# A change to a kernel

A Trainium2 kernel in raw Bass. Each change is traced through the code before it is run; then its result is given, and at the end why.

## The inputs

The reference program's inputs, by name, type and shape:

~~~text
L0_attn_x: float32 [2, 1024, 256]
L0_attn_Wqk: float32 [256, 256]
L0_attn_bqk: float32 [256]
L0_attn_Wv: float32 [256, 256]
L0_attn_bv: float32 [256]
L0_attn_Wu: float32 [256, 256]
L0_attn_bu: float32 [256]
L0_attn_Wo: float32 [256, 256]
L0_attn_bo: float32 [256]
L0_attn_ln_g: float32 [256]
L0_attn_ln_b: float32 [256]
L0_ffn_gate_w: float32 [8, 256]
L0_ffn_w1: float32 [8, 512, 256]
L0_ffn_w2: float32 [8, 256, 512]
L0_ffn_w3: float32 [8, 512, 256]
~~~

## The kernel

This version passes the check below. Parts that the changes do not touch are left out, as marked.

~~~python
import math
from contextlib import ExitStack
import concourse.bass as bass
from concourse import mybir
F32 = mybir.dt.float32
F16 = mybir.dt.float16
I32 = mybir.dt.int32
ALU = mybir.AluOpType
ACT = mybir.ActivationFunctionType
AX = mybir.AxisListType
P = 128
D = 256
KD = D // P
TOKENS = 2048
BATCHES = 2
TT = TOKENS // P
TB = TT // BATCHES
NP = TT // 2
HD = 16
E = 8
I = 512
IC = I // P
TOPK = 2
ST = TOPK * TOKENS // P + E - 1
PADS = ST - TOPK * TOKENS // P
WCOLS = 2 * KD * I + IC * D
W1, W3, W2 = 0, KD * I, 2 * KD * I
ROW = D + 2
AC = E + 4 * D
GATE, WU, WQ, WO = 0, E, E + D, E + 3 * D
SCALE = 64.0
K_SCALE = SCALE
V_SCALE = 2.0 * SCALE
KV_SCALE = 1.0 / K_SCALE
# ... lines 35 to 41 stand in the diff
    with ctx:
        def sb(name, shape, dt=F32):
            return ctx.enter_context(nc.sbuf_tensor(name, shape, dt))
        def psum(name):
            return ctx.enter_context(nc.psum_tensor(name, [P, 512], F32))
        def sem(name):
            return ctx.enter_context(nc.semaphore(name))
        def view(base, start, shape, dt=F32):
            n = 1
            for s in shape:
                n *= s
            words = n if dt != F16 else n // 2
            v = base[:, start:start + words]
            if dt != F32:
                v = v.bitcast(dt)
            if len(shape) == 2:
                v = v.rearrange("p (a b) -> p a b", b=shape[1])
            if len(shape) == 3:
                v = v.rearrange("p (a b c) -> p a b c", b=shape[1], c=shape[2])
            return v
        regions = sb("regions", [P, (E + 2) * WCOLS])
        w16 = regions[:, 0:E * WCOLS].bitcast(F16).rearrange("p (e h c) -> p e h c", e=E, h=2)
        attn32 = view(regions, 9 * WCOLS, [KD * AC])
        wa16 = sb("wa16", [P, 2, KD * AC], F16)
        area = sb("area", [P, TT * D])
        xrow = sb("xrow", [P, TT, ROW])
        xT = sb("xT", [P, TT, 2 * KD, P], F16)
        uT = xT[:, :, :, :].rearrange("p t c i -> p (t c i)").bitcast(F32)
        kT = sb("kT", [P, TT, 2 * KD, P], F16)
        xn32 = kT[:, :, :, :].rearrange("p t c i -> p (t c i)").bitcast(F32).rearrange("p (t d) -> p t d", d=D)
# ... lines 72 to 83 left out
        before = sb("before", [P, E, E])
        step128 = sb("step128", [P, TT])
        tile_no = sb("tile_no", [P, ST])
        pad_no = sb("pad_no", [P, PADS])
        stats = sb("stats", [P, TT, 6])
        mv = sb("mv", [P, TT, 2])
        rstd = sb("rstd", [P, TT])
        m16 = sb("m16", [P, TT, E], F16)
        slot = sb("slot", [P, TOPK, TT], I32)
        gap_in = sb("gap_in", [P, TT])
        gate2 = sb("gate2", [P, TT])
        warm = sb("warm", [P, 1])
        padslot = sb("padslot", [P, PADS], I32)
        tile_expert = sb("tile_expert", [P, ST], I32)
# ... lines 98 to 101 left out
        shift = sb("shift", [P, TT])
        kv32 = [view(area, 512 * r, [2 * D]) for r in range(CH)]
        krow = view(area, 2048, [CH, 2 * D], F16)
        n32 = view(area, 512, [2, D])
        n16 = view(area, 1024, [2, 2 * D], F16)
        yT = view(area, 1536, [KD, 2 * P])
        z32 = view(area, 2048, [KD * 2 * P])
        z16 = view(area, 2560, [2, KD * 2 * P], F16)
        fin = view(area, 3072, [2, D])
        stats2 = view(area, 3584, [2, 6])
        mv2 = view(area, 3600, [2, 2])
        rstd2 = view(area, 3608, [2])
        stage = regions[:, E * WCOLS:(E + 2) * WCOLS]
        xg = [view(stage, 256 * r, [2 * KD, P], F16) for r in range(4)]
        meta = [view(stage, 1024 + 4 * r, [2]) for r in range(4)]
        s32 = [view(stage, 1040 + 512 * r, [I]) for r in range(2)]
        h32 = [view(stage, 2064 + 512 * r, [I]) for r in range(2)]
        h16 = [view(stage, 3088 + 512 * r, [2, I], F16) for r in range(2)]
        ysb = [view(stage, 4112 + 256 * r, [D]) for r in range(2)]
        hT = [view(stage, 4624 + 512 * r, [2 * IC, P], F16) for r in range(2)]
        bank = [psum(f"bank{i}") for i in range(8)]
        ps_gate, ps_route = bank[0], bank[1]
        ps_qv, ps_kv = bank[2:4] + bank[6:8], bank[4:6]
        ps_x, ps_u = ps_qv, bank[0:2]
        ps_a, ps_b = bank[0:2], bank[2:4]
        ps_y = bank[4:6]
# ... lines 128 to 134 stand in the diff
        pool_const = sem("pool_const")
        consts_ready = sem("consts_ready")
        log_scale_set = sem("log_scale_set")
        qv_bias_loaded = sem("qv_bias_loaded")
        bias_hi = sem("bias_hi")
        bias_scaled = sem("bias_scaled")
        bias_lo = sem("bias_lo")
        warm_done = sem("warm_done")
        attn_hi = sem("attn_hi")
        attn_lo = sem("attn_lo")
# ... lines 145 to 150 stand in the diff
        mv_done = sem("mv_done")
        rstd_done = sem("rstd_done")
# ... lines 153 to 158 stand in the diff
        scores_done = sem("scores_done")
        route_step = sem("route_step")
        gap_ready = sem("gap_ready")
        gexp_ready = sem("gexp_ready")
        mask_ready = sem("mask_ready")
        ranks_done = sem("ranks_done")
        gate_ready = sem("gate_ready")
        slot_ready = sem("slot_ready")
        scattered1 = [sem(f"scattered1_{g}") for g in range(TT // CH)]
        pads_scattered = sem("pads_scattered")
        gate2_placed = sem("gate2_placed")
# ... lines 170 to 172 left out
        exps_ready = sem("exps_ready")
        kv32_ready = sem("kv32_ready")
# ... lines 175 to 216 left out
            eng.wait_ge(semaphore, value)
            eng.sem_inc(held, 1)
        x_tiles = x.rearrange("(t p) d -> p t d", p=P)
        out_pairs = out[0:TOKENS, :].rearrange("(i j p) d -> p i j d", j=2, p=P)
        slot_tiles = slots.rearrange("(s p) c -> p s c", p=P)
        slots16 = slots.bitcast(F16).rearrange("(s p) c -> s p c", p=P)
        xrow16 = xrow[:, :, 0:D].bitcast(F16)
        def loops(make):
            make(0, 0)
            return [(1, NP // BATCHES, 0), (NP // BATCHES, NP, 1)]
        block = ctx.enter_context(nc.Block())
# ... lines 228 to 235 stand in the diff
            def load_expert(e):
                sp.dma_start(regions[:, (e + 2) * WCOLS:(e + 3) * WCOLS], wexp[e]).then_inc(raw_loaded[e], 16)
            for e in range(E - 1):
                load_expert(e)
            sp.wait_ge(attn_lo, 1 + KD)
            load_expert(E - 1)
            def transpose_k(g):
                sp.wait_ge(kl_ready, CH * (g + 1))
                sp.dma_start_transpose(kT[:, CH * g:CH * (g + 1), :, :].rearrange("p t c i -> p (t c) i"),
                                       krow[:, :, :].rearrange("p t d -> p (t d)")).then_inc(kT_done, 16)
            transpose_k(0)
            sp.dma_start(out[0:TOKENS, :], x).then_inc(base_written, 16)
            sp.wait_ge(consts_ready, 1)
            sp.dma_start(out[TOKENS:TOKENS + P, :], padrow[:, 0:D]).then_inc(base_written, 16)
            transpose_k(1)
            transpose_k(2)
            for g in range(TT // CH):
                sp.wait_ge(scattered1[g], 16 * CH)
            sp.wait_ge(pads_scattered, 16 * PADS)
            sp.wait_ge(scattered2, 16 * TT)
            sp.wait_ge(w_lo, E - 2)
            def load_x(t, r, first=False):
                if not first:
                    hold(sp, b_done, t - 3)
                sp.dma_start_transpose(
                    xg[r], slots16[bass.ds(t, 1), :, 0:2 * D].rearrange("a p c -> (a p) c")
                ).then_inc(xg_loaded[r], 16)
            def slot_step(t, r, first=False, more=True):
                r2 = r % 2
                hold(sp, hl_ready, t + 1)
                if not (first and r < 2):
                    hold(sp, y_done, t - 1)
                sp.dma_start_transpose(hT[r2], h16[r2][:, :, :].rearrange("p h i -> p (h i)")
                                       ).then_inc(hT_done[r2], 16)
                if more:
                    load_x(t + 3, (r + 3) % 4, first and r == 0)
                if not first:
                    hold(sp, y_added, 16 * (t - 3))
                sp.dma_start(meta[r], slot_tiles[:, bass.ds(t, 1), D:ROW].rearrange("p a c -> p (a c)")
# ... lines 275 to 281 left out
            with sp.Fori(1, NP) as i:
                for r in range(4):
                    slot_step(4 * i + r, r)
            for t in range(4 * NP, ST):
                slot_step(t, t % 4, more=t + 3 < ST)
            sp.wait_ge(y_added, 16 * ST)
            sp.wait_ge(fin_added, 16 * NP)
        @block.gpsimd
        def _(pool):
# ... lines 291 to 294 left out
            g.memset(before[:], 1.0).then_inc(pool_const, 1)
            g.memset(padrow[:], 0.0).then_inc(pool_const, 1)
            g.memset(ones[:], 1.0).then_inc(pool_const, 1)
            g.iota(rev[:], pattern=[[-1, E]], base=E, channel_multiplier=0,
                   allow_small_or_imprecise_dtypes=True).then_inc(pool_const, 1)
            g.iota(step128[:], pattern=[[P, TT]], base=0, channel_multiplier=0,
                   allow_small_or_imprecise_dtypes=True).then_inc(pool_const, 1)
            g.iota(tile_no[:], pattern=[[1, ST]], base=0, channel_multiplier=0,
                   allow_small_or_imprecise_dtypes=True).then_inc(pool_const, 1)
            g.iota(pad_no[:], pattern=[[P, PADS]], base=0, channel_multiplier=1,
                   allow_small_or_imprecise_dtypes=True).then_inc(pool_const, 1)
            g.iota(xrow[:, :, D:D + 1].bitcast(I32), pattern=[[P, TT], [0, 1]], base=0,
                   channel_multiplier=1).then_inc(pool_const, 1)
            g.iota(row_no[:], pattern=[[0, 1]], base=0, channel_multiplier=1,
                   allow_small_or_imprecise_dtypes=True).then_inc(pool_const, 1)
            pool.wait_ge(pool_const, 12)
            g.affine_select(out=ident[:], in_=ident[:], compare_op=ALU.not_equal, fill=1.0, base=0,
                            pattern=[[-1, P]], channel_multiplier=1).then_inc(pool_const, 1)
            g.affine_select(out=strict[:], in_=strict[:], compare_op=ALU.is_gt, fill=0.0, base=0,
                            pattern=[[1, P]], channel_multiplier=-1).then_inc(pool_const, 1)
            g.affine_select(out=before[:], in_=before[:], compare_op=ALU.is_gt, fill=0.0, base=0,
                            pattern=[[1, E], [-1, E]], channel_multiplier=0).then_inc(pool_const, 1)
            blocks = kv_mask[:, :].rearrange("p (g d) -> p g d", d=HD)
            g.affine_select(out=blocks, in_=blocks, compare_op=ALU.is_ge, fill=0.0, base=0,
                            pattern=[[-HD, P // HD], [0, HD]], channel_multiplier=1).then_inc(pool_const, 1)
            g.iota(padrow[:, D:D + 1].bitcast(I32), pattern=[[0, 1]], base=TOKENS,
                   channel_multiplier=1).then_inc(pool_const, 1)
            pool.wait_ge(pool_const, 17)
            g.affine_select(out=blocks, in_=blocks, compare_op=ALU.is_ge, fill=0.0, base=HD - 1,
                            pattern=[[HD, P // HD], [0, HD]], channel_multiplier=-1).then_inc(consts_ready, 1)
            pool.wait_ge(qv_bias_loaded, 16)
            g.tensor_scalar(qv_bias[:, 0:D], qv_bias[:, 0:D], SCALE, SCALE, ALU.mult, ALU.add
# ... lines 327 to 333 stand in the diff
            pool.wait_ge(bias_hi, 1)
# ... lines 335 to 349 stand in the diff
            pool.wait_ge(slot_ready, 2)
            for c in range(PADS):
                scatter(padslot[:, c:c + 1], padrow[:]).then_inc(pads_scattered, 16)
            for c in range(TT // CH):
                pool.wait_ge(scattered1[c], 16 * CH)
                g.tensor_copy(xrow[:, CH * c:CH * (c + 1), D + 1:D + 2],
                              gate2[:, CH * c:CH * (c + 1)].unsqueeze(2)).then_inc(gate2_placed, 1)
                pool.wait_ge(gate2_placed, c + 1)
                for t in range(CH * c, CH * (c + 1)):
                    scatter(slot[:, 1, t:t + 1], xrow[:, t, :]).then_inc(scattered2, 16)
            def add_expert(t, r, r2):
                hold(pool, y_ready, t + 1)
                g.indirect_dma_start(out, bass.IndirectOffsetOnAxis(ap=meta[r][:, 0:1].bitcast(I32), axis=0),
                                     ysb[r2], None, compute_op=ALU.add).then_inc(y_added, 16)
                pool.wait_ge(y_added, 16 * (t + 1))
            def add_attention(p):
                hold(pool, fin_ready, p + 1)
                g.dma_start(out_pairs[:, bass.ds(p, 1), :, :].rearrange("p a j d -> p (a j) d"), fin,
                            accum_op=ALU.add).then_inc(fin_added, 16)
# ... lines 369 to 377 left out
            for t in range(4 * NP, ST):
                add_expert(t, t % 4, t % 2)
        @block.scalar
        def _(act):
            a = nc.scalar
            act.wait_ge(log_scale_set, 1)
            a.activation(warm[:], log_scale[:], ACT.Exp).then_inc(warm_done, 1)
            act.wait_ge(bias_scaled, 2)
            a.activation(qv_bias16[:], qv_bias[:], ACT.Copy).then_inc(bias_hi, 1)
            def x_hi(t):
                act.wait_ge(xn_ready, t + 1)
                a.activation(xrow16[:, t, 0:D], xn32[:, t, :], ACT.Copy).then_inc(xh_ready, 1)
            def xT_out(t):
# ... lines 391 to 397 stand in the diff
            act.wait_ge(attn_loaded, 16)
            a.activation(wa16[:, 0, :], attn32, ACT.Copy, scale=SCALE).then_inc(attn_hi, 1)
# ... lines 400 to 410 stand in the diff
                act.wait_ge(raw_loaded[e], 16)
# ... lines 412 to 420 stand in the diff
            def exps(i, first=False, tiles=range(CH)):
                for r in tiles:
                    t = CH * i + r
                    act.wait_ge(qv_done, t + 1)
                    if not first:
                        act.wait_ge(kl_ready, t + 1 - CH)
                        act.wait_ge(kv_mm, t + 1 - CH)
                    a.activation(kv32[r][:, 0:D], ps_qv[r][:, 0:D], ACT.Exp, bias=log_scale[:, 0:1],
                                 scale=1.0 / SCALE).then_inc(exps_ready, 1)
                    a.activation(kv32[r][:, D:2 * D], ps_qv[r][:, D:2 * D], ACT.Tanh, scale=0.5 / SCALE
                                 ).then_inc(exps_ready, 1)
            def halves(i, first=False):
                if not first:
                    act.wait_ge(kT_done, 16 * i)
                for r in range(CH):
                    t = CH * i + r
                    act.wait_ge(kv32_ready, 2 * (t + 1))
                    a.activation(krow[:, r, 0:D], kv32[r][:, 0:D], ACT.Copy, bias=-SCALE
                                 ).then_inc(kh_ready, 1)
                    a.activation(kv32[r][:, 0:D], kv32[r][:, 0:D], ACT.Copy, bias=-SCALE
                                 ).then_inc(kh_ready, 1)
            def kv_halves(b):
                act.wait_ge(kvm_ready, 2 * (b + 1))
                a.activation(kv16[:, b, 0, :], kvm[:, :, :].rearrange("p c d -> p (c d)"), ACT.Copy
                             ).then_inc(kv_hi, 1)
            def u_out(p):
                act.wait_ge(u_done, p + 1)
                if p == 0:
                    act.wait_ge(bias_loaded, 32)
                for c in range(KD):
                    a.activation(uT[:, (p * KD + c) * 2 * P:(p * KD + c + 1) * 2 * P],
# ... lines 452 to 469 stand in the diff
            halves(2)
            kv_halves(0)
# ... lines 472 to 484 stand in the diff
                act.wait_ge(a_done, t + 1)
                wait(act, h_ready, t - 1)
                a.activation(s32[r2], ps_a[r2][:], ACT.Silu, scale=1.0 / SCALE).then_inc(s_ready, 1)
            def h_hi(t, r2, visit2):
                act.wait_ge(h_ready, t + 1)
                wait(act, hT_done[r2], 16 * visit2)
                a.activation(h16[r2][:, 0, :], h32[r2], ACT.Copy).then_inc(hh_ready, 1)
            def y_out(t, r, r2, visit):
                act.wait_ge(y_done, t + 1)
                act.wait_ge(meta_loaded[r], 16 * (visit + 1))
                wait(act, y_added, 16 * (t - 1))
                a.activation(ysb[r2], ps_y[r2][:, 0:D], ACT.Copy, scale=meta[r][:, 1:2]
                             ).then_inc(y_ready, 1)
            def u_gates(p):
                pair = uT[:, bass.ds(p * KD * 2 * P, KD * 2 * P)]
                if isinstance(p, int) and p == 0:
                    act.wait_ge(uT_ready, KD * NP)
                a.activation(pair, pair, ACT.Silu).then_inc(gates_ready, 1)
            def n_hi(p):
                act.wait_ge(n_ready, 2 * (p + 1))
                wait(act, nT_done, p)
                a.activation(n16[:, :, 0:D], n32, ACT.Copy).then_inc(nh_ready, 1)
            def y_norm(p):
                act.wait_ge(nT_done, p + 1)
                wait(act, z_ready, p)
                for c in range(KD):
                    a.activation(yT[:, c, :], ps_c0[:, c * 2 * P:(c + 1) * 2 * P], ACT.Identity,
                                 bias=par[:, 2, c:c + 1], scale=par[:, 1, c:c + 1]).then_inc(yT_ready, 1)
            def z_hi(p):
                act.wait_ge(z_ready, p + 1)
                wait(act, f_done, p)
                a.activation(z16[:, 0, :], z32, ACT.Copy).then_inc(zh_ready, 1)
# ... lines 517 to 541 left out
            for t in range(4 * NP, ST):
# ... lines 543 to 545 left out
            for t in range(ST - 2, ST):
                y_out(t, t % 4, t % 2, t // 4)
        @block.vector
        def _(dve):
            v = nc.vector
            v.memset(log_scale[:], math.log(SCALE) - 1.0).then_inc(log_scale_set, 1)
            def rsqrt(y, var, ve, sq, eps, done, call):
                n = [RSQRT_OPS * call]
                def link(instruction):
                    n[0] = n[0] + 1
                    instruction.then_inc(done, 1)
                    dve.wait_ge(done, n[0])
                link(v.tensor_scalar(ve, var, eps, None, ALU.add))
                link(v.tensor_scalar(y.bitcast(I32), ve.bitcast(I32), -0.5, float(0x5f3759df),
                                     ALU.mult, ALU.add))
                for _ in range(NEWTON):
                    link(v.tensor_tensor(sq, y, y, ALU.mult))
                    link(v.scalar_tensor_tensor(sq, sq, -0.5, ve, ALU.mult, ALU.mult))
# ... lines 564 to 569 stand in the diff
                    v.bn_aggr(mv[:, t, :], stats[:, t, :]).then_inc(mv_done, 1)
                dve.wait_ge(mv_done, t0 + n)
                rsqrt(rstd[:, t0:t0 + n], mv[:, t0:t0 + n, 1:2].rearrange("p t a -> p (t a)"),
                      newton[:, 0, t0:t0 + n], newton[:, 1, t0:t0 + n], EPS, rstd_done, call)
                v.scalar_tensor_tensor(shift[:, t0:t0 + n], mv[:, t0:t0 + n, 0:1].rearrange("p t a -> p (t a)"),
                                       -1.0, rstd[:, t0:t0 + n], ALU.mult, ALU.mult).then_inc(shift_ready, 1)
            def rows(t0, n):
                for t in range(t0, t0 + n):
                    v.tensor_scalar(xn32[:, t, :], area[:, t * D:(t + 1) * D], rstd[:, t:t + 1], shift[:, t:t + 1],
                                    ALU.mult, ALU.add).then_inc(xn_ready, 1)
            def attn_part(chunks, c0, c1):
                def cols(u):
# ... lines 582 to 609 stand in the diff
                    n *= s
# ... lines 611 to 627 stand in the diff
            padf = tmp([PADS, E])
            padn = tmp([PADS])
            def per_tile(u):
                return u.unsqueeze(2).broadcast_to([P, TT, E])
            def per_expert(u):
                return u.unsqueeze(1).broadcast_to([P, TT, E])
            dve.wait_ge(consts_ready, 1)
            dve.wait_ge(scores_done, TT)
            sc = ps_gate[:, 0:TT * E].rearrange("p (t e) -> p t e", e=E)
            chain(v.tensor_reduce(first, sc, AX.X, ALU.max))
            chain(v.tensor_tensor(hit1, sc, per_tile(first), ALU.is_equal))
            chain(v.tensor_tensor(pick, hit1, per_expert(rev[:]), ALU.mult))
            chain(v.tensor_reduce(i1, pick, AX.X, ALU.max))
            chain(v.tensor_tensor(hit1, per_expert(rev[:]), per_tile(i1), ALU.is_equal))
            chain(v.scalar_tensor_tensor(sc2, hit1, -BIG, sc, ALU.mult, ALU.add))
            chain(v.tensor_reduce(second, sc2, AX.X, ALU.max))
            v.tensor_tensor(gap_in[:], second, first, ALU.subtract).then_inc(gap_ready, 1)
            chain(v.tensor_tensor(hit2, sc2, per_tile(second), ALU.is_equal))
            chain(v.tensor_tensor(pick, hit2, per_expert(rev[:]), ALU.mult))
# ... lines 647 to 652 stand in the diff
                                  step128[:].unsqueeze(1).broadcast_to([P, E, TT]), ALU.is_gt))
            chain(v.tensor_reduce(tiles, over, AX.X, ALU.add))
            chain(v.tensor_tensor(sums, before[:], tiles.unsqueeze(1).broadcast_to([P, E, E]), ALU.mult))
            chain(v.tensor_reduce(base, sums, AX.X, ALU.add))
            chain(v.scalar_tensor_tensor(dest, per_expert(base), float(P),
                                         ps_route[:, 0:TT * E].rearrange("p (t e) -> p t e", e=E),
                                         ALU.mult, ALU.add))
            chain(v.tensor_tensor(part, hits, dest.rearrange("p t e -> p (t e)").unsqueeze(1).broadcast_to(
                [P, TOPK, TT * E]), ALU.mult))
# ... lines 662 to 693 stand in the diff
                    dve.wait_ge(kh_ready, 2 * (t + 1))
                    v.tensor_tensor(krow[:, r, D:2 * D], kv32[r][:, 0:D], krow[:, r, 0:D],
                                    ALU.subtract).then_inc(kl_ready, 1)
            def kv_blocks(b):
                dve.wait_ge(kv_mm, TB * (b + 1))
                if b > 0:
                    dve.wait_ge(kv_ready, b)
                for c in range(KD):
                    v.tensor_tensor(kvm[:, c, :], ps_kv[c][:, 0:P], kv_mask[:], ALU.mult
                                    ).then_inc(kvm_ready, 1)
            def kv_lo(b):
# ... lines 705 to 711 stand in the diff
            kv_maps(1)
            expert_lo(3)
            k_lo(1)
            expert_lo(4)
            kv_maps(2)
            kv_blocks(0)
            expert_lo(5)
            k_lo(2)
            kv_lo(0)
            expert_lo(6)
            kv_maps(3)
# ... lines 723 to 726 left out
            def h_mul(t, r2):
# ... lines 728 to 730 left out
                v.scalar_tensor_tensor(h32[r2], ps_b[r2][:], 1.0 / SCALE, s32[r2],
                                       ALU.mult, ALU.mult).then_inc(h_ready, 1)
            def h_lo(t, r2):
                dve.wait_ge(hh_ready, t + 1)
                v.tensor_tensor(h16[r2][:, 1, :], h32[r2], h16[r2][:, 0, :], ALU.subtract
                                ).then_inc(hl_ready, 1)
            def center(p):
# ... lines 738 to 746 left out
                for j in range(2):
                    v.tensor_scalar(n32[:, j, :], ps_c1[:, j * D:(j + 1) * D], mv2[:, j, 0:1],
                                    rstd2[:, j:j + 1], ALU.subtract, ALU.mult).then_inc(n_ready, 1)
            def n_lo(p):
                dve.wait_ge(nh_ready, p + 1)
                v.tensor_tensor(n16[:, :, D:2 * D], n32, n16[:, :, 0:D], ALU.subtract
                                ).then_inc(nl_ready, 1)
            def z_mul(p):
                dve.wait_ge(yT_ready, 2 * (p + 1))
                dve.wait_ge(gates_ready, p + 1)
                v.tensor_tensor(z32, yT[:, :, :].rearrange("p c t -> p (c t)"),
                                uT[:, bass.ds(p * KD * 2 * P, KD * 2 * P)], ALU.mult).then_inc(z_ready, 1)
            def z_lo(p):
                dve.wait_ge(zh_ready, p + 1)
                v.tensor_tensor(z16[:, 1, :], z32, z16[:, 0, :], ALU.subtract).then_inc(zl_ready, 1)
            def finish(p):
                dve.wait_ge(f_done, p + 1)
                wait(dve, fin_added, 16 * p)
                v.scalar_tensor_tensor(fin, ps_c1[:, :].rearrange("p (j d) -> p j d", d=D), 1.0 / SCALE,
                                       o_bias[:].unsqueeze(1).broadcast_to([P, 2, D]),
                                       ALU.mult, ALU.add).then_inc(fin_ready, 1)
# ... lines 768 to 781 left out
                finish(p)
            dve.wait_ge(w_lo, E - 1)
            dve.wait_ge(kT_done, 16 * (TT // CH))
            for lo, hi, b in loops(step):
                with dve.Fori(lo, hi) as p:
                    step(p, b)
            for t in range(4 * NP, ST):
                h_mul(t, t % 2)
                h_lo(t, t % 2)
        @block.tensor
        def _(pe):
# ... lines 793 to 799 stand in the diff
                    last = mm(ps_x[t % CH][:, c * P:(c + 1) * P], xrow16[:, t, c * P:(c + 1) * P], ident[:],
# ... lines 801 to 810 stand in the diff
                    for n, (w, d) in enumerate(PASSES):
                        last = mm(ps_gate[:, t * E:(t + 1) * E], xT[:, t, KD * d + k, :],
                                  wa16[:, w, k * AC + GATE:k * AC + GATE + E],
                                  start=(k == 0 and n == 0), stop=(k == KD - 1 and n == 2))
                last.then_inc(scores_done, 1)
            pe.wait_ge(consts_ready, 1)
            for t in range(TT):
                turn_x(t)
                if t == CH + 2:
                    pe.wait_ge(attn_lo, 1)
                if t >= CH + 2:
# ... lines 822 to 824 left out
            def qv(t):
                r = t % CH
                wait(pe, kv32_ready, 2 * (t + 1 - CH))
                mm(ps_qv[r][:], ones[0:2, :], qv_bias16[:], start=True, stop=False)
                for k in range(KD):
                    for n, (w, d) in enumerate(PASSES):
                        last = mm(ps_qv[r][:], xT[:, t, KD * d + k, :],
                                  wa16[:, w, k * AC + WQ:k * AC + WQ + 2 * D],
# ... lines 833 to 847 left out
            def kv(t):
# ... lines 849 to 851 left out
                pe.wait_ge(kv32_ready, 2 * (t + 1))
                if t == TB:
                    pe.wait_ge(kvm_ready, KD)
                for c in range(KD):
                    last = mm(ps_kv[c][:, 0:P], kv32[r][:, c * P:(c + 1) * P],
                              kv32[r][:, D + c * P:D + (c + 1) * P], start=start, stop=stop,
# ... lines 858 to 860 left out
                qv(t)
            def u_proj(p):
                if p == 0:
                    pe.wait_ge(slot_ready, 3)
                if p >= 2:
                    pe.wait_ge(uT_ready, 2 * (p - 1))
                for c in range(KD):
                    for k in range(KD):
                        at = k * AC + WU + c * P
                        for n, (w, d) in enumerate(PASSES):
                            last = mm(ps_u[p % 2][:, c * 2 * P:(c + 1) * 2 * P].rearrange("p (j i) -> p j i", j=2),
# ... lines 872 to 884 stand in the diff
                e = expert_of(t)
                pe.wait_ge(xg_loaded[r], 16 * (visit + 1))
                for bank_, col, done, taken in ((ps_a[r2], W1, a_done, s_ready), (ps_b[r2], W3, b_done, h_ready)):
                    wait(pe, taken, t - 1)
                    for k in range(KD):
                        at = col + k * I
                        for n, (w, d) in enumerate(PASSES):
                            last = mm(bank_[:], xg[r][:, KD * d + k, :],
                                      w16[:, bass.ds(e, 1), w, at:at + I].rearrange("p a c -> p (a c)"),
                                      start=(k == 0 and n == 0), stop=(k == KD - 1 and n == 2))
                    last.then_inc(done, 1)
            def down(t, r2, visit2):
# ... lines 897 to 899 left out
                for c in range(IC):
                    at = W2 + c * D
                    for n, (w, d) in enumerate(PASSES):
                        last = mm(ps_y[r2][:, 0:D], hT[r2][:, IC * d + c, :],
                                  w16[:, bass.ds(e, 1), w, at:at + D].rearrange("p a c -> p (a c)"),
# ... lines 905 to 926 left out
            def project(p):
                pe.wait_ge(zl_ready, p + 1)
                for j in range(2):
                    for c in range(KD):
                        at = c * AC + WO
                        for n, (w, d) in enumerate(PASSES):
                            last = mm(ps_c1[:, j * D:(j + 1) * D],
                                      z16[:, d, c * 2 * P + j * P:c * 2 * P + (j + 1) * P],
                                      wa16[:, w, at:at + D],
                                      start=(c == 0 and n == 0), stop=(c == KD - 1 and n == 2))
                last.then_inc(f_done, 1)
            def step(p, b):
# ... lines 939 to 947 left out
                hidden(t + 1, 1, 1, p)
                if rest:
                    down(t - 1, 1, 2 * p - 1)
                hidden(t + 2, 2, 0, p)
                down(t, 0, 2 * p)
                if rest:
                    turn(p)
                hidden(t + 3, 3, 1, p)
                if not rest:
                    turn(p)
# ... lines 958 to 964 stand in the diff
                with pe.Fori(lo, hi) as p:
                    step(p, b)
            for t in range(4 * NP, ST):
                hidden(t, t % 4, t % 2, t // 4)
                down(t - 2, t % 2, (t - 2) // 2)
            for t in range(ST - 2, ST):
                down(t, t % 2, t // 2)
def kernel(**inputs):
    import numpy as np
    import concourse.bacc as bacc
    from concourse.bass_utils import run_bass_kernel_spmd
# ... lines 976 to 979 left out
    rows = [get("ffn_gate_w").T, get("attn_Wu"), get("attn_Wqk"), get("attn_Wv"), get("attn_Wo")]
    wattn = np.concatenate(rows, axis=1).reshape(KD, P, AC).transpose(1, 0, 2).reshape(P, KD * AC)
# ... lines 982 to 998 left out
~~~

## The check

Each version is built for the chip and then run in the instruction-level simulator with its race detector on. The run must end, and the outputs must be finite and agree with the reference within bounds. A version can fail by a data race, a semaphore race, a deadlock, NaN or inf, wrong values, a read of memory that it has not written, or a refusal by the build. The simulator fills memory that was never written with NaN and refuses most reads of bytes that still belong to an earlier tile.

## Change 1, to the kernel above

~~~diff
--- before.py
+++ after.py
@@ -35,7 +35,13 @@
 EPS = 1e-5
 BIG = 1e30
 CH = 4
+XM = CH + (TT - CH) // 2
+DVE_TURNED = (5, 9, 13)
+DVE_LO = 13
+POOL_COLS = W2
 NEWTON = 3
+ROUTE_WORDS = 3 * TT * E + 2 * TOPK * TT * E + 6 * TT + TOPK * TT + E * TT + 5 * E + E * E \
+    + ST * (E - 1) + ST + PADS * E + PADS
 RSQRT_OPS = 2 + 3 * NEWTON
 def build(nc, x, wattn, wexp, params, bias_rows, out):
     ctx = ExitStack()
@@ -128,7 +134,8 @@
         ps_c0, ps_c1 = bank[6], bank[7]
         slots = nc.dram_tensor("slots", [ST * P, ROW], F32, kind="Internal").ap()
         x_first = sem("x_first")
-        x_rest = sem("x_rest")
+        x_mid = sem("x_mid")
+        x_last = sem("x_last")
         attn_loaded = sem("attn_loaded")
         bias_loaded = sem("bias_loaded")
         raw_loaded = [sem(f"raw_loaded{e}") for e in range(E)]
@@ -145,6 +152,7 @@
         w_hi = sem("w_hi")
         w_scaled = sem("w_scaled")
         w_lo_pool = sem("w_lo_pool")
+        w_lo_0 = sem("w_lo_0")
         w_lo = sem("w_lo")
         shift_ready = sem("shift_ready")
         st_done = sem("st_done")
@@ -153,6 +161,7 @@
         xn_ready = sem("xn_ready")
         xh_ready = sem("xh_ready")
         xl_ready = sem("xl_ready")
+        xl_dve = sem("xl_dve")
         x_turned = sem("x_turned")
         xT_act = sem("xT_act")
         xT_dve = sem("xT_dve")
@@ -228,8 +237,9 @@
         @block.sync
         def _(sp):
             sp.dma_start(view(area, 0, [CH, D]), x_tiles[:, 0:CH, :]).then_inc(x_first, 16)
+            sp.dma_start(view(area, CH * D, [XM - CH, D]), x_tiles[:, CH:XM, :]).then_inc(x_mid, 16)
+            sp.dma_start(view(area, XM * D, [TT - XM, D]), x_tiles[:, XM:TT, :]).then_inc(x_last, 16)
             sp.dma_start(qv_bias[:], bias_rows[0:2 * D].partition_broadcast(2)).then_inc(qv_bias_loaded, 16)
-            sp.dma_start(view(area, CH * D, [TT - CH, D]), x_tiles[:, CH:TT, :]).then_inc(x_rest, 16)
             sp.dma_start(attn32, wattn).then_inc(attn_loaded, 16)
             sp.dma_start(par[:], params).then_inc(bias_loaded, 16)
             sp.dma_start(o_bias[:], bias_rows[2 * D:3 * D].partition_broadcast(P)).then_inc(bias_loaded, 16)
@@ -327,7 +337,7 @@
                             ).then_inc(bias_scaled, 1)
             g.tensor_scalar(qv_bias[:, D:2 * D], qv_bias[:, D:2 * D], SCALE, None, ALU.mult
                             ).then_inc(bias_scaled, 1)
-            for t in range(TT):
+            for t in range(DVE_LO):
                 pool.wait_ge(xh_ready, t + 1)
                 g.tensor_tensor(xrow16[:, t, D:2 * D], xn32[:, t, :], xrow16[:, t, 0:D],
                                 ALU.subtract).then_inc(xl_ready, 1)
@@ -335,15 +345,14 @@
             g.tensor_scalar(qv_bias32[:], qv_bias16[:], row_no[:, 0:1], None, ALU.mult).then_inc(bias_lo, 1)
             pool.wait_ge(bias_lo, 1)
             g.tensor_tensor(qv_bias16[:], qv_bias[:], qv_bias32[:], ALU.subtract).then_inc(bias_lo, 1)
-            for n in range(2):
-                part = slice(n * WCOLS // 2, (n + 1) * WCOLS // 2)
-                pool.wait_ge(w_scaled, n + 1)
-                g.tensor_tensor(w16[:, 0, 1, part], regions[:, 2 * WCOLS:3 * WCOLS][:, part],
-                                w16[:, 0, 0, part], ALU.subtract).then_inc(w_lo_pool, 1)
+            pool.wait_ge(w_scaled, 1)
+            g.tensor_tensor(w16[:, 0, 1, 0:POOL_COLS], regions[:, 2 * WCOLS:2 * WCOLS + POOL_COLS],
+                            w16[:, 0, 0, 0:POOL_COLS], ALU.subtract).then_inc(w_lo_pool, 1)
             def scatter(index, row):
                 return g.indirect_dma_start(slots, bass.IndirectOffsetOnAxis(ap=index, axis=0), row, None)
             pool.wait_ge(slot_ready, 1)
-            pool.wait_ge(xl_ready, TT)
+            pool.wait_ge(xl_ready, DVE_LO)
+            pool.wait_ge(xl_dve, TT - DVE_LO)
             pool.wait_ge(gate_ready, 2)
             for t in range(TT):
                 scatter(slot[:, 0, t:t + 1], xrow[:, t, :]).then_inc(scattered1[t // CH], 16)
@@ -391,7 +400,10 @@
                 act.wait_ge(x_turned, t + 1)
                 a.activation(xT[:, t, :, :].rearrange("p c i -> p (c i)"), ps_x[t % CH][:],
                              ACT.Copy).then_inc(xT_act, 1)
+            act.wait_ge(shift_ready, 1)
             for t in range(CH):
+                a.activation(xn32[:, t, :], view(area, t * D, [D]), ACT.Identity, bias=shift[:, t:t + 1],
+                             scale=rstd[:, t:t + 1]).then_inc(xn_ready, 1)
                 x_hi(t)
             for t in range(CH):
                 xT_out(t)
@@ -400,11 +412,12 @@
             x_hi(CH)
             x_hi(CH + 1)
             x_hi(CH + 2)
-            for t in range(CH, TT, 2):
-                for more in (t + 3, t + 4):
+            for t in range(CH, TT):
+                for more in (2 * t - 1, 2 * t):
                     if more < TT:
                         x_hi(more)
-                xT_out(t)
+                if t not in DVE_TURNED:
+                    xT_out(t)
             def raw(e):
                 return regions[:, (e + 2) * WCOLS:(e + 3) * WCOLS]
             def hi(e):
@@ -412,9 +425,8 @@
                 a.activation(w16[:, e, 0, :], raw(e), ACT.Copy, scale=SCALE).then_inc(w_hi, 1)
             hi(0)
             act.wait_ge(w_hi, 1)
-            for n in range(2):
-                part = raw(0)[:, n * WCOLS // 2:(n + 1) * WCOLS // 2]
-                a.activation(part, part, ACT.Copy, scale=SCALE).then_inc(w_scaled, 1)
+            part = raw(0)[:, 0:POOL_COLS]
+            a.activation(part, part, ACT.Copy, scale=SCALE).then_inc(w_scaled, 1)
             act.wait_ge(gap_ready, 1)
             a.activation(gate2[:], gap_in[:], ACT.Exp, scale=1.0 / SCALE).then_inc(gexp_ready, 1)
             hi(1)
@@ -452,18 +464,21 @@
                                  ps_u[p % 2][:, c * 2 * P:(c + 1) * 2 * P], ACT.Identity,
                                  bias=par[:, 0, c:c + 1], scale=1.0 / SCALE).then_inc(uT_ready, 1)
             exps(0, first=True, tiles=range(CH - 1))
-            act.wait_ge(w_lo_pool, 2)
+            act.wait_ge(w_lo_pool, 1)
+            act.wait_ge(w_lo_0, 1)
             hi(2)
             exps(0, first=True, tiles=range(CH - 1, CH))
             halves(0, first=True)
+            u_out(0)
+            u_out(1)
             act.wait_ge(w_lo, 1)
             hi(3)
             exps(1)
             act.wait_ge(w_lo, 2)
             hi(4)
             halves(1)
-            u_out(0)
-            u_out(1)
+            u_out(2)
+            u_out(3)
             act.wait_ge(w_lo, 3)
             hi(5)
             exps(2)
@@ -472,13 +487,13 @@
             act.wait_ge(w_lo, 4)
             hi(6)
             exps(3)
-            u_out(2)
-            u_out(3)
+            u_out(4)
+            u_out(5)
             act.wait_ge(w_lo, 5)
             hi(7)
             halves(3)
-            for p in range(NP // 2, NP):
-                u_out(p)
+            u_out(6)
+            u_out(7)
             a.activation(warm[:], log_scale[:], ACT.Silu).then_inc(warm_done, 1)
             kv_halves(1)
             def silu(t, r2):
@@ -564,6 +579,10 @@
                     link(v.scalar_tensor_tensor(y, sq, 1.5, y, ALU.add, ALU.mult))
             def norm(t0, n, call):
                 for t in range(t0, t0 + n):
+                    if t == CH:
+                        dve.wait_ge(x_mid, 16)
+                    if t == XM:
+                        dve.wait_ge(x_last, 16)
                     v.bn_stats(stats[:, t, :], area[:, t * D:(t + 1) * D]).then_inc(st_done, 1)
                 for t in range(t0, t0 + n):
                     dve.wait_ge(st_done, t + 1)
@@ -582,28 +601,46 @@
                     return u.rearrange("p (k c) -> p k c", c=AC)[:, chunks, c0:c1]
                 v.scalar_tensor_tensor(cols(wa16[:, 1, :]), cols(attn32), SCALE, cols(wa16[:, 0, :]),
                                        ALU.mult, ALU.subtract).then_inc(attn_lo, 1)
+            def x_lo_dve(t):
+                dve.wait_ge(xh_ready, t + 1)
+                v.tensor_tensor(xrow16[:, t, D:2 * D], xn32[:, t, :], xrow16[:, t, 0:D],
+                                ALU.subtract).then_inc(xl_dve, 1)
+            def xT_out_dve(t):
+                dve.wait_ge(x_turned, t + 1)
+                v.tensor_copy(xT[:, t, :, :].rearrange("p c i -> p (c i)"), ps_x[t % CH][:]
+                              ).then_inc(xT_dve, 1)
             dve.wait_ge(x_first, 16)
             norm(0, CH, 0)
-            dve.wait_ge(shift_ready, 1)
-            rows(0, CH)
-            dve.wait_ge(x_rest, 16)
             norm(CH, TT - CH, 1)
             dve.wait_ge(shift_ready, 2)
+            dve.wait_ge(xn_ready, CH)
             rows(CH, TT - CH)
             dve.wait_ge(attn_hi, 1)
             attn_part(slice(0, KD), 0, E)
-            for t in range(CH + 1, TT, 2):
-                dve.wait_ge(x_turned, t + 1)
-                v.tensor_copy(xT[:, t, :, :].rearrange("p c i -> p (c i)"), ps_x[t % CH][:]
-                              ).then_inc(xT_dve, 1)
-                if (t - CH) // 2 < KD:
-                    chunk = (t - CH) // 2
-                    attn_part(slice(chunk, chunk + 1), E, AC)
+            for n in range(TT - DVE_LO):
+                xT_out_dve(DVE_TURNED[n])
+                x_lo_dve(DVE_LO + n)
+                if n < KD:
+                    attn_part(slice(n, n + 1), E, AC)
             def expert_lo(e):
                 dve.wait_ge(w_hi, e + 1)
                 v.scalar_tensor_tensor(w16[:, e, 1, :], regions[:, (e + 2) * WCOLS:(e + 3) * WCOLS], SCALE,
                                        w16[:, e, 0, :], ALU.mult, ALU.subtract).then_inc(w_lo, 1)
-            at = [TT * D // 2]
+            def k_map(t):
+                r = t % CH
+                dve.wait_ge(exps_ready, 2 * t + 2)
+                v.scalar_tensor_tensor(kv32[r][:, 0:D], kv32[r][:, 0:D], SCALE, ps_qv[r][:, 0:D],
+                                       ALU.min, ALU.max).then_inc(kv32_ready, 1)
+            def v_map(t):
+                r = t % CH
+                dve.wait_ge(exps_ready, 2 * t + 2)
+                v.scalar_tensor_tensor(kv32[r][:, D:2 * D], kv32[r][:, D:2 * D], 1.0,
+                                       ps_qv[r][:, D:2 * D], ALU.add, ALU.mult).then_inc(kv32_ready, 1)
+            def kv_maps(i):
+                for t in range(CH * i, CH * (i + 1)):
+                    k_map(t)
+                    v_map(t)
+            at = [TT * D - ROUTE_WORDS]
             def tmp(shape):
                 n = 1
                 for s in shape:
@@ -611,17 +648,19 @@
                 at[0] += n
                 return view(area, at[0] - n, shape)
             count = [0]
-            def chain(instruction):
+            def chain(instruction, meanwhile=None, t=0):
                 count[0] += 1
                 instruction.then_inc(route_step, 1)
+                if meanwhile:
+                    meanwhile(t)
                 dve.wait_ge(route_step, count[0])
             sc2, pick, dest = [tmp([TT, E]) for _ in range(3)]
             hits, part = [tmp([TOPK, TT * E]) for _ in range(2)]
             hit1, hit2 = [hits[:, k, :].rearrange("p (t e) -> p t e", e=E) for k in range(TOPK)]
             first, second, i1, i2, gap, ge1 = [tmp([TT]) for _ in range(6)]
             slotf = tmp([TOPK, TT])
+            over = tmp([E, TT])
             tiles, base, end, lower, freed = [tmp([E]) for _ in range(5)]
-            over = tmp([E, TT])
             sums = tmp([E, E])
             expf = tmp([ST, E - 1])
             expn = tmp([ST])
@@ -647,6 +686,15 @@
             chain(v.tensor_reduce(i2, pick, AX.X, ALU.max))
             chain(v.tensor_tensor(hit2, per_expert(rev[:]), per_tile(i2), ALU.is_equal))
             v.tensor_tensor(m16[:], hit1, hit2, ALU.add).then_inc(mask_ready, 1)
+            dve.wait_ge(w_hi, 1)
+            v.scalar_tensor_tensor(w16[:, 0, 1, POOL_COLS:WCOLS],
+                                   regions[:, 2 * WCOLS + POOL_COLS:3 * WCOLS], SCALE,
+                                   w16[:, 0, 0, POOL_COLS:WCOLS], ALU.mult, ALU.subtract).then_inc(w_lo_0, 1)
+            dve.wait_ge(gexp_ready, 1)
+            chain(v.tensor_scalar(ge1, gate2[:], SCALE, SCALE, ALU.mult, ALU.add))
+            chain(v.reciprocal(gap, ge1))
+            v.tensor_copy(xrow[:, :, D + 1:D + 2], gap.unsqueeze(2)).then_inc(gate_ready, 1)
+            v.tensor_tensor(gate2[:], gate2[:], gap, ALU.mult).then_inc(gate_ready, 1)
             dve.wait_ge(ranks_done, 1)
             total = ps_route[:, TT * E:TT * E + E]
             chain(v.tensor_tensor(over, total.unsqueeze(2).broadcast_to([P, E, TT]),
@@ -662,32 +710,19 @@
             chain(v.tensor_reduce(slotf.rearrange("p k t -> p (k t)"),
                                   part.rearrange("p k (t e) -> p (k t) e", e=E), AX.X, ALU.add))
             v.tensor_copy(slot[:], slotf).then_inc(slot_ready, 1)
-            dve.wait_ge(gexp_ready, 1)
-            chain(v.tensor_scalar(ge1, gate2[:], SCALE, SCALE, ALU.mult, ALU.add))
-            chain(v.reciprocal(gap, ge1))
-            v.tensor_copy(xrow[:, :, D + 1:D + 2], gap.unsqueeze(2)).then_inc(gate_ready, 1)
-            v.tensor_tensor(gate2[:], gate2[:], gap, ALU.mult).then_inc(gate_ready, 1)
-            chain(v.tensor_tensor(sums, before[:], total.unsqueeze(1).broadcast_to([P, E, E]), ALU.mult))
-            chain(v.tensor_reduce(lower, sums, AX.X, ALU.add))
-            chain(v.scalar_tensor_tensor(freed, base, float(P), lower, ALU.mult, ALU.subtract))
+            chain(v.tensor_tensor(sums, before[:], total.unsqueeze(1).broadcast_to([P, E, E]), ALU.mult), k_map, 0)
+            chain(v.tensor_reduce(lower, sums, AX.X, ALU.add), v_map, 0)
+            chain(v.scalar_tensor_tensor(freed, base, float(P), lower, ALU.mult, ALU.subtract), k_map, 1)
             chain(v.tensor_tensor(padf, pad_no[:].unsqueeze(2).broadcast_to([P, PADS, E]),
-                                  freed.unsqueeze(1).broadcast_to([P, PADS, E]), ALU.is_ge))
-            chain(v.tensor_tensor(padf, padf, total.unsqueeze(1).broadcast_to([P, PADS, E]), ALU.mult))
-            chain(v.tensor_reduce(padn, padf, AX.X, ALU.add))
+                                  freed.unsqueeze(1).broadcast_to([P, PADS, E]), ALU.is_ge), v_map, 1)
+            chain(v.tensor_tensor(padf, padf, total.unsqueeze(1).broadcast_to([P, PADS, E]), ALU.mult), k_map, 2)
+            chain(v.tensor_reduce(padn, padf, AX.X, ALU.add), v_map, 2)
             v.tensor_tensor(padslot[:], padn, pad_no[:], ALU.add).then_inc(slot_ready, 1)
-            chain(v.tensor_tensor(end, base, tiles, ALU.add))
+            chain(v.tensor_tensor(end, base, tiles, ALU.add), k_map, 3)
             chain(v.tensor_tensor(expf, end[:, 0:E - 1].unsqueeze(1).broadcast_to([P, ST, E - 1]),
-                                  tile_no[:].unsqueeze(2).broadcast_to([P, ST, E - 1]), ALU.is_le))
+                                  tile_no[:].unsqueeze(2).broadcast_to([P, ST, E - 1]), ALU.is_le), v_map, 3)
             chain(v.tensor_reduce(expn, expf, AX.X, ALU.add))
             v.tensor_copy(tile_expert[:], expn).then_inc(slot_ready, 1)
-            def kv_maps(i):
-                for r in range(CH):
-                    t = CH * i + r
-                    dve.wait_ge(exps_ready, 2 * (t + 1))
-                    v.scalar_tensor_tensor(kv32[r][:, 0:D], kv32[r][:, 0:D], SCALE, ps_qv[r][:, 0:D],
-                                           ALU.min, ALU.max).then_inc(kv32_ready, 1)
-                    v.scalar_tensor_tensor(kv32[r][:, D:2 * D], kv32[r][:, D:2 * D], 1.0,
-                                           ps_qv[r][:, D:2 * D], ALU.add, ALU.mult).then_inc(kv32_ready, 1)
             def k_lo(i):
                 for r in range(CH):
                     t = CH * i + r
@@ -705,7 +740,6 @@
                 dve.wait_ge(kv_hi, b + 1)
                 v.tensor_tensor(kv16[:, b, 1, :], kvm[:, :, :].rearrange("p c d -> p (c d)"),
                                 kv16[:, b, 0, :], ALU.subtract).then_inc(kv_ready, 1)
-            kv_maps(0)
             expert_lo(1)
             k_lo(0)
             expert_lo(2)
@@ -793,7 +827,10 @@
             mm = nc.tensor.matmul
             PASSES = ((0, 0), (0, 1), (1, 0))
             def turn_x(t):
-                pe.wait_ge(xl_ready, t + 1)
+                if t < DVE_LO:
+                    pe.wait_ge(xl_ready, t + 1)
+                else:
+                    pe.wait_ge(xl_dve, t + 1 - DVE_LO)
                 if t >= CH:
                     wait_xT(t - CH)
                 for c in range(2 * KD):
@@ -801,10 +838,10 @@
                               start=True, stop=True)
                 last.then_inc(x_turned, 1)
             def wait_xT(t):
-                if t > CH and t % 2 == 1:
-                    pe.wait_ge(xT_dve, (t - CH + 1) // 2)
+                if t in DVE_TURNED:
+                    pe.wait_ge(xT_dve, DVE_TURNED.index(t) + 1)
                 else:
-                    pe.wait_ge(xT_act, t + 1 if t < CH else CH + (t - CH) // 2 + 1)
+                    pe.wait_ge(xT_act, t + 1 - sum(u < t for u in DVE_TURNED))
             def score(t):
                 wait_xT(t)
                 for k in range(KD):
@@ -872,13 +909,16 @@
                                       wa16[:, w, at:at + P], xT[:, 2 * p:2 * p + 2, KD * d + k, :],
                                       start=(k == 0 and n == 0), stop=(k == KD - 1 and n == 2))
                 last.then_inc(u_done, 1)
+            u_proj(0)
+            u_proj(1)
             for g in range(TT // CH):
                 for t in range(CH * g, CH * (g + 1)):
                     if t + CH < TT:
                         qv(t + CH)
                     kv(t)
-                u_proj(2 * g)
-                u_proj(2 * g + 1)
+                if g + 1 < TT // CH:
+                    u_proj(2 * g + 2)
+                    u_proj(2 * g + 3)
             def expert_of(t):
                 return pe.value_load(tile_expert[0:1, bass.ds(t, 1)], min_val=0, max_val=E - 1)
             def hidden(t, r, r2, visit):
@@ -958,7 +998,8 @@
                 down(t + 1, 1, 2 * p)
                 project(p)
             pe.wait_ge(slot_ready, 3)
-            pe.wait_ge(w_lo_pool, 2)
+            pe.wait_ge(w_lo_pool, 1)
+            pe.wait_ge(w_lo_0, 1)
             pe.wait_ge(w_lo, E - 1)
             pe.wait_ge(uT_ready, 2 * NP)
             for lo, hi, b in loops(step):
~~~

### Trace

1. The diff in order.
- Constants XM, DVE_TURNED, DVE_LO, POOL_COLS, ROUTE_WORDS.
- x_rest is split into x_mid and x_last; w_lo_0 and xl_dve are new semaphores.
- Pool makes 13 x low halves and part of expert 0's low half.
- ACT normalises tiles 0..3, turns xT except 5, 9 and 13, scales only columns 0:W2 of raw(0), and runs u_out earlier.
- DVE takes x lows 13..15, xT copies 5, 9, 13 and the rest of expert 0. Route scratch moves, gates move before ranks_done, and k_map/v_map of tiles 0..3 go inside the chain.
- PE has new wait counts, and u_proj runs a group earlier.

2. x loads. XM = 4 + 6 = 10. The pieces cover tiles 0..3, 4..9 and 10..15 of `area`. `norm` waits `x_mid` at t=4 and `x_last` at t=10 before bn_stats; rows follow both. Every load precedes its readers.

3. ACT normalisation. Is `shift` or `rstd` read early? `act.wait_ge(shift_ready, 1)` is met by the first shift instruction, which DVE issues only after the rstd link waits. The second norm writes columns 4..15, disjoint from ACT's. Scale and bias as [P,1] operands are what the Trainium skill's ScalarE page allows for ACTIVATE.

4. xn_ready now has two incrementing engines. Could x_hi(0)'s wait for 1 be met by DVE? DVE's `dve.wait_ge(xn_ready, CH)` stands before `rows(CH, ...)`, so values 1..4 are ACT's and 5..16 DVE's. The wait separates them.

5. x lows. Pool does t 0..12; DVE does 13, 14, 15 with xl_dve 1, 2, 3. turn_x(13) waits 1, turn_x(15) waits 3; the scatter waits 13 and 3. The counts agree.

6. xT counts. ACT turns 0-4, 6-8, 10-12, 14, 15, which is 13 tiles. wait_xT(6) asks 7-1 = 6 (0-4, 6); wait_xT(10) asks 11-2 = 9; wait_xT(15) asks 13. DVE tiles ask 1, 2, 3. All match.

7. Can this stretch lock? DVE: copy 5, low 13, attn 0, copy 9, low 14, attn 1, copy 13, low 15. Low 13 needs x_hi(13), which ACT issues at t=7 after xT_out(6), needing turn_x(6), which needs xT(2). Copy 9 needs turn_x(9), which needs copy 5. Copy 13 needs turn_x(13), which needs low 13 and copy 9. Low 15 needs x_hi(15) at t=8, after xT_out(7). The score offset is left out, but the printed wait for attn_lo 1 is served before copy 5. Every edge points backwards, so no cycle. attn_lo still totals 1 + KD = 3, which SP's load of expert 7 needs.

8. Expert 0. POOL_COLS = W2 = 2048, WCOLS = 3072. ACT scales raw(0)[0:2048] in place after `w_hi` 1, so hi(0) has finished reading. Pool subtracts those after w_scaled 1. DVE reads 2048:3072 unscaled, with SCALE in its instruction, after w_hi 1. The ranges are disjoint and together complete. hi(2) writes w16[2], which lies on raw(0): it waits both `w_lo_pool` 1 and `w_lo_0` 1. PE waits both before the experts.

9. Route scratch. ROUTE_WORDS: 384+512+96+32+128+40+64+273+39+56+7 = 1631, so it starts at 4096-1631 = 2465 and the tmp list ends at 4096 exactly. kv32 is 0..2047, clear. krow is 2048..3071 and overlaps: sc2 2465-2592, pick to 2720, dest to 2848, hits to 3104.

10. Do ACT's halves(0) writes race with that scratch? Tile 2 high is 2560-2687 after kv32_ready 6, tile 3 high 2816-2943 after 8. kv32_ready first rises in k_map(0), issued after the `slotf` reduction was waited on by route_step, which follows the last reads of dest and hits. m16's read of hits lacks a DVE wait of its own, but mask_ready leads PE to ranks_done, which DVE awaits. Scratch behind hits (part, sums, padf and so on) starts at 3105, above krow. `over` moved, but at 3489 it is clear too.

11. Scratch against raw x: tiles 9..15 under it are read by DVE rows, whose results pass through PE to `scores_done`, TT, awaited before the first chain instruction. ACT reads only tiles 0..3. exps writes 0..2047 after qv_done, which is behind the same scores.

12. k_map/v_map in the chain. k_map(t) waits exps_ready 2t+2, so both of ACT's reads of that ps_qv bank are over; ACT's next tile uses another of the banks 2, 3, 6, 7. kv32_ready order is k0, v0, k1, ... as before. `kv_maps(0)` is removed, and all eight pieces appear in the chain. qv(t+4) awaits 2(t+1), so PE does not write a bank under DVE's read.

13. Lock here? u_proj(0) waits slot_ready 3, behind v_map(3), which needs exps tile 3. ACT issues that after w_lo_pool 1, w_lo_0 1 and hi(2). Pool's part needs w_scaled only, before its slot_ready wait; DVE's part is before ranks_done. The four first qv stand before u_proj. gexp_ready, now awaited earlier, needs gap_ready, which DVE has already issued. No cycle.

14. Gates. ge1 and gap are chained; the xrow weight and gate2 writes each raise gate_ready, and Pool waits 2 before scattering. Nothing from ranks feeds them.

15. u_proj earlier. uT pair p occupies xT tiles 2p and 2p+1. u_proj(2g+2), (2g+3) read tiles 4g+4..4g+7, just after qv of those tiles. The TensorE page of the Trainium skill has matmuls completing in program order, so u_done also covers qv's reads before u_out overwrites. Banks 0 and 1: u_proj(0) waits slot_ready 3, after DVE's last read of ps_route; p≥2 waits uT_ready 2(p-1).

16. ACT order against PE: u_out(2), (3) need group 0 only; u_proj(4), (5) need uT_ready 6 and 8, given before exps(2). exps(3) needs qv(12..15) and kv_mm 12, both before u_proj(6); that needs uT_ready 10, given by u_out(4) after exps(3). u_out(6), (7) follow group 2. Indices 0..7 appear once each, so uT_ready reaches 16.

17. Forecast. No fault has been found in order, counts or values. The riskiest access is ACT's krow write over the moved scratch, closed by ACT's wait on `kv32_ready` in halves(0), which first rises in k_map(0), issued after the slotf reduction. The version should pass; left-out lines keep some doubt.

Verdict before the run: it passes the check (chance of passing: 87 in 100).

### Result

The version passed the check.

## Why change 1 passed

A near version failed with a data race:

~~~text
PsumBankConflict: PSUM bank conflict (core 0): DVE READ(bank2) and the earlier Activation READ(bank2) both use PSUM bank 2, partitions 0-31, and nothing orders them: the earlier instruction is Activation instruction #37 and engine DVE is only synchronized with Activation instructions through #36.
Prior Instruction I-768 : ACT Activation out=[dt.float32@area_set+256:[[4096, 128], [1, 256]]] in=[dt.float32@bank2_set+256:[[512, 128], [1, 256]], 0, 0.0078125, 0] func=ActivationFunctionType.Tanh  update:S[exps_ready]++1
[cut]
~~~

From that version to this one:

~~~diff
--- before.py
+++ after.py
@@ -37,5 +37,5 @@
 CH = 4
 XM = CH + (TT - CH) // 2
-DVE_TURNED = (5, 8, 11, 14)
+DVE_TURNED = (5, 9, 13)
 DVE_LO = 13
 POOL_COLS = W2
@@ -401,5 +401,8 @@
                 a.activation(xT[:, t, :, :].rearrange("p c i -> p (c i)"), ps_x[t % CH][:],
                              ACT.Copy).then_inc(xT_act, 1)
+            act.wait_ge(shift_ready, 1)
             for t in range(CH):
+                a.activation(xn32[:, t, :], view(area, t * D, [D]), ACT.Identity, bias=shift[:, t:t + 1],
+                             scale=rstd[:, t:t + 1]).then_inc(xn_ready, 1)
                 x_hi(t)
             for t in range(CH):
@@ -609,8 +612,7 @@
             dve.wait_ge(x_first, 16)
             norm(0, CH, 0)
-            dve.wait_ge(shift_ready, 1)
-            rows(0, CH)
             norm(CH, TT - CH, 1)
             dve.wait_ge(shift_ready, 2)
+            dve.wait_ge(xn_ready, CH)
             rows(CH, TT - CH)
             dve.wait_ge(attn_hi, 1)
@@ -621,6 +623,4 @@
                 if n < KD:
                     attn_part(slice(n, n + 1), E, AC)
-            for t in DVE_TURNED[TT - DVE_LO:]:
-                xT_out_dve(t)
             def expert_lo(e):
                 dve.wait_ge(w_hi, e + 1)
@@ -629,5 +629,5 @@
             def k_map(t):
                 r = t % CH
-                dve.wait_ge(exps_ready, 2 * t + 1)
+                dve.wait_ge(exps_ready, 2 * t + 2)
                 v.scalar_tensor_tensor(kv32[r][:, 0:D], kv32[r][:, 0:D], SCALE, ps_qv[r][:, 0:D],
                                        ALU.min, ALU.max).then_inc(kv32_ready, 1)
~~~

The easiest place to break was the moved `k_map`, which DVE now runs inside the routing chain while ACT works on the same tile. ACT reads `ps_qv[r]` twice per tile: Exp on columns 0:D, then Tanh on D:2 * D, each raising `exps_ready` by 1. For tile 0 both lie in bank 2.

In the near version `k_map` had `dve.wait_ge(exps_ready, 2 * t + 1)`. At t = 0 that is 1: Exp is done, Tanh need not be. The message names that Tanh, writing `area_set+256` and reading `bank2_set+256`, as Activation #37, with DVE synchronized only through #36. It prints no DVE instruction; likely it is `k_map(0)`.

The passing version waits `2 * t + 2`, so both ACT reads have finished before DVE touches the bank. The old `kv_maps` waited `2 * (t + 1)`, the same value.

The deciding rule comes from the message and agrees with the Trainium skill's PSUM page: two engines on one bank and quadrant collide even when both read, and in disjoint columns. No chip run of either version is shown. `PE` is held off the bank by `wait(pe, kv32_ready, 2 * (t + 1 - CH))`.

The trace in hindsight. Step 12 decided the case: it states that `k_map(t)` waits `exps_ready` 2t+2, "so both of ACT's reads of that ps_qv bank are over", which is the protection the near version lacked. Recounts hold: ROUTE_WORDS is 1631, the scratch starts at 2465, `hits` ends at 3104, and ACT turns 13 xT tiles. Step 17 named the krow write as riskiest; step 10 closes it soundly, but the near version broke on the bank that step 12 covers. Step 13's "four first qv" rests partly on a left-out loop header, and step 7's score offset is also left out. The pass settles both doubts for the simulator only.

To carry over. When a read of a PSUM bank is split off and moved next to another engine's reads of that bank, check that its wait counts every one of those reads, including reads of other columns, and not just the one that produces its operand.
